# A change to a kernel

A Trainium2 kernel in raw Bass. Each change is traced through the code before it is run; then its result is given, and at the end why.

## The inputs

The reference program's inputs, by name, type and shape:

~~~text
x: float32 [8, 128, 512]
itok_B_0_23: int32 [8]
condB_coeffs: float32 [8]
L0_cond_W: float32 [512, 512]
L0_cond_b: float32 [512]
L0_cond_lora_As: float32 [32, 512, 16]
L0_cond_lora_Bs: float32 [32, 16, 512]
L0_attn_Wq: float32 [512, 4096]
L0_attn_Wk: float32 [512, 1024]
L0_attn_Wv: float32 [512, 1024]
L0_attn_Wo: float32 [4096, 512]
L0_attn_bo: float32 [512]
L0_ffn_gate_w: float32 [513, 3]
L0_ffn_gate_b: float32 [3]
L0_ffn_w1: float32 [3, 512, 512]
L0_ffn_b1: float32 [3, 512]
L0_ffn_w2: float32 [3, 512, 512]
L0_ffn_b2: float32 [3, 512]
~~~

## The kernel

This version passes the check below. Parts that the changes do not touch are left out, as marked.

~~~python
from contextlib import ExitStack
import concourse.bass as bass
from concourse import mybir
ALU = mybir.AluOpType
ACT = mybir.ActivationFunctionType
F32 = mybir.dt.float32
F32R = mybir.dt.float32r
I32 = mybir.dt.int32
AX_X = mybir.AxisListType.X
P = 128
B = 8
C = 512
KT = C // P
NG = 8
REP = 4
R = 16
LORA_SCALE = 2.0
NE = 3
VISION = int(P * 0.3)
ITEMS = NG * B
WA = C + 2 * P
HEADS = REP + 1
MASKED = -1e30
LOOP_FROM, LOOP_TO, UNROLL = 4, 56, 4
STEPS = ITEMS + 4
PREP_AT = ITEMS - 4
UNITS = [(0, 0), (1, 0), (0, 1), (1, 1), (2, 0), (2, 1)]
def live(m):
    return not isinstance(m, int) or 0 <= m < ITEMS
def reached(eng, sem, value):
    if not isinstance(value, int) or value > 0:
        eng.wait_ge(sem, value)
def tiles_in(n):
    j = 2 * (n - ITEMS - 1) if isinstance(n, int) else -1
    return (j, j + 1) if j >= 0 else ()
def steps(eng, step):
    for n in range(LOOP_FROM):
        step(n, n % UNROLL)
    with eng.Fori(LOOP_FROM // UNROLL, LOOP_TO // UNROLL, 1) as i:
        for u in range(UNROLL):
            step(i * UNROLL + u, u)
    for n in range(LOOP_TO, STEPS):
        step(n, n % UNROLL)
def adaln_attention_moe(nc, x, itok, coeffs, W, bias, lora_As, lora_Bs, Wq, Wk, Wv, Wo, bo,
                        gate_w, gate_b, w1, b1, w2, b2,
                        c_cos, c_sin, c_mask, c_ident, c_lora, c_mean, c_first, out):
    with ExitStack() as ctx:
        place = [16512]
        def sb(name, cols, dt=F32, at=None):
            start = place[0] if at is None else at
            if at is None:
                place[0] += (cols * 4 + 31) // 32 * 32
            return nc.alloc_sbuf_tensor_at(name, [P, cols], dt, offset=start)
        acc = sb("acc", B * C)
# ... lines 55 to 79 left out
        at_qkT = place[0]
        qkT = sb("qkT", HEADS * P)
        at_v = place[0]
        v_hi, v_lo = sb("v_hi", 4 * P, F32R), sb("v_lo", 4 * P, F32R)
        at_probs = place[0]
        probs = sb("probs", C)
        pT_hi, pT_lo = sb("pT_hi", C, F32R), sb("pT_lo", C, F32R)
        oT_hi, oT_lo = sb("oT_hi", C, F32R), sb("oT_lo", C, F32R)
        cos_t, sin_t = sb("cos_t", HEADS * P), sb("sin_t", HEADS * P)
        mask = sb("mask", P)
        neg_max, row_sum, row_inv = sb("neg_max", 8), sb("row_sum", 8), sb("row_inv", 8)
        at_cond = place[0]
        xT_hi, xT_lo = sb("xT_hi", KT * B * P, F32R), sb("xT_lo", KT * B * P, F32R)
        bo_bc = sb("bo_bc", C)
        W_sb = sb("W_sb", KT * C, at=at_wa + 4 * 4 * WA)
        u_hi = sb("u_hi", B * P, F32R, at=at_wa + 4 * 14 * WA)
        u_lo = sb("u_lo", B * P, F32R, at=at_wa + 4 * 4 * WA + 4 * KT * C)
        WT_hi = sb("WT_hi", KT * C, F32R, at=at_wo + 4 * 4 * C)
        WT_lo = sb("WT_lo", KT * C, F32R, at=at_wo + 4 * 12 * C)
        la_raw = sb("la_raw", B * KT * R, at=at_qkT)
        la_hi, la_lo = (sb(f"la_{i}", B * KT * R, F32R, at=at_v + 4 * i * C) for i in range(2))
        lb_raw = sb("lb_raw", C, at=at_probs)
        u_f = sb("u_f", B * P, at=at_probs + 4 * C)
        lb_hi, lb_lo = (sb(f"lb_{i}", C, F32R, at=at_probs + 4 * (3 + i) * C) for i in range(2))
        h2T_hi = sb("h2T_hi", KT * B * P, F32R, at=at_cond)
        h2T_lo = sb("h2T_lo", KT * B * P, F32R, at=at_cond + 4 * KT * B * P)
        square, even, low = ([sb(f"{name}{q}", C, at=at_hT + 4 * C * (2 * i + q)) for q in range(2)]
                             for i, name in enumerate(("square", "even", "low")))
        h2 = [sb(f"h2_{q}", C, at=at_cond + 8 * KT * B * P + 4 * C * q) for q in range(2)]
        h2_of = lambda r: h2[r % 2]
        late = [at_hT + 4 * C * 6]
        def sb_late(name, cols, dt=F32):
            late[0] += cols * 4
            assert late[0] <= at_cond
            return sb(name, cols, dt, at=late[0] - cols * 4)
# ... lines 115 to 118 left out
        psum = ctx.enter_context(nc.psum_tensor("psum", [P, 8 * 512], F32))
        def bank(i, lo=0, hi=512):
            return psum[:, i * 512 + lo:i * 512 + hi]
        Q_BANK, KV_BANK, T_BANK, H2_BANK, S_BANK, PT_BANK, PV_BANK, Y_BANK = range(8)
        DOWN_BANKS = (S_BANK, PT_BANK, T_BANK, H2_BANK)
        KT_AT = 2 * P
        def sem(name):
            return ctx.enter_context(nc.semaphore(name))
        s_x, s_W, s_lora = [sem(f"s_x{i}") for i in range(4)], sem("s_W"), sem("s_lora")
        s_ident, s_small, s_const = sem("s_ident"), sem("s_small"), sem("s_const")
        s_issue, s_b2, s_bias, s_lora_hl = sem("s_issue"), sem("s_b2"), sem("s_bias"), sem("s_lora_hl")
        s_raw_a = [sem("s_raw_a0"), sem("s_raw_a1")]
        s_raw_o = [sem("s_raw_o0"), sem("s_raw_o1")]
        s_wa_hi, s_wa_lo, s_wo_hi, s_wo_lo = sem("s_wa_hi"), sem("s_wa_lo"), sem("s_wo_hi"), sem("s_wo_lo")
        s_tr, s_tr_hi, s_tr_lo = sem("s_tr"), sem("s_tr_hi"), sem("s_tr_lo")
        s_u, s_uT, s_cond, s_hT, s_acc0 = sem("s_u"), sem("s_uT"), sem("s_cond"), sem("s_hT"), sem("s_acc0")
        s_prep0, s_gate = sem("s_prep0"), sem("s_gate")
        s_hs_hi, s_hs_lo, s_qkv, s_v_hi, s_v_lo = (sem("s_hs_hi"), sem("s_hs_lo"), sem("s_qkv"),
                                                   sem("s_v_hi"), sem("s_v_lo"))
        s_rot, s_qk, s_T, s_qkT, s_S = sem("s_rot"), sem("s_qk"), sem("s_T"), sem("s_qkT"), sem("s_S")
        s_masked, s_max, s_exp, s_inv, s_probs = (sem("s_masked"), sem("s_max"), sem("s_exp"),
                                                   sem("s_inv"), sem("s_probs"))
        s_PT, s_pT_hi, s_pT_lo = sem("s_PT"), sem("s_pT_hi"), sem("s_pT_lo")
        s_PV, s_oT_hi, s_oT_lo = sem("s_PV"), sem("s_oT_hi"), sem("s_oT_lo")
        s_Y, s_acc = sem("s_Y"), sem("s_acc")
        s_square, s_quad, s_even, s_poly, s_abs = (sem("s_square"), sem("s_quad"), sem("s_even"),
                                                   sem("s_poly"), sem("s_abs"))
        s_h2T, s_h2_hi, s_h2_lo, s_logit = sem("s_h2T"), sem("s_h2_hi"), sem("s_h2_lo"), sem("s_logit")
        s_gmax, s_gexp, s_rank, s_pick, s_link = (sem("s_gmax"), sem("s_gexp"), sem("s_rank"),
                                                  sem("s_pick"), sem("s_link"))
        s_up, s_act, s_a_hi, s_a_lo, s_down, s_moe = (sem("s_up"), sem("s_act"), sem("s_a_hi"),
                                                      sem("s_a_lo"), sem("s_down"), sem("s_moe"))
        s_gate_mm, s_gate_T = sem("s_gate_mm"), sem("s_gate_T")
        s_out = sem("s_out")
        s_link_pool = sem("s_link_pool")
        N_SMALL, N_CONST = 3, 9
        EXPERT0 = 4 * NG
        def load_a(eng, c, slot):
            reached(eng, s_wa_lo, c - 1)
            eng.sem_inc(s_issue, 1)
            to = raw_a[:, slot * WA:(slot + 1) * WA]
            if isinstance(c, int) and c >= EXPERT0:
                e, k = divmod(c - EXPERT0, KT)
                eng.dma_start(to[:, 0:C], w1[e, k * P:(k + 1) * P, :]).then_inc(s_raw_a[slot], 48)
                return
            rows, g = bass.ds((c & 3) * P, P), (c >> 2) & 7
            eng.dma_start(to[:, 0:C], Wq[rows, bass.ds(g * C, C)]).then_inc(s_raw_a[slot], 16)
            eng.dma_start(to[:, C:C + P], Wk[rows, bass.ds(g * P, P)]).then_inc(s_raw_a[slot], 16)
            eng.dma_start(to[:, C + P:WA], Wv[rows, bass.ds(g * P, P)]).then_inc(s_raw_a[slot], 16)
        def load_o(eng, c, slot):
            reached(eng, s_wo_lo, c - 1)
            eng.sem_inc(s_issue, 1)
            if isinstance(c, int) and c >= EXPERT0:
                e, k = divmod(c - EXPERT0, KT)
                src = w2[e, k * P:(k + 1) * P, :]
            else:
                src = Wo[bass.ds(c * P, P), :]
            eng.dma_start(raw_o[:, slot * C:(slot + 1) * C], src).then_inc(s_raw_o[slot], 16)
        def a_cols(c):
            return C if isinstance(c, int) and c >= EXPERT0 else WA
        def split_a_hi(c, slot):
            n = a_cols(c)
            nc.scalar.wait_ge(s_raw_a[slot], 24 * (c - slot) + 48)
            nc.scalar.copy(wa_hi[:, bass.ds((c & 7) * WA, n)],
                           raw_a[:, slot * WA:slot * WA + n]).then_inc(s_wa_hi, 1)
        def split_o_hi(c, slot):
            nc.scalar.wait_ge(s_raw_o[slot], 8 * (c - slot) + 16)
            nc.scalar.copy(wo_hi[:, bass.ds((c & 7) * C, C)],
                           raw_o[:, slot * C:(slot + 1) * C]).then_inc(s_wo_hi, 1)
        def split_a_lo(c, slot):
            n = a_cols(c)
            nc.gpsimd.wait_ge(s_wa_hi, c + 1)
            at = bass.ds((c & 7) * WA, n)
            nc.gpsimd.tensor_tensor(wa_lo[:, at], raw_a[:, slot * WA:slot * WA + n],
                                    wa_hi[:, at].bitcast(F32), ALU.subtract).then_inc(s_wa_lo, 1)
        def split_o_lo(c, slot):
            nc.gpsimd.wait_ge(s_wo_hi, c + 1)
            at = bass.ds((c & 7) * C, C)
            nc.gpsimd.tensor_tensor(wo_lo[:, at], raw_o[:, slot * C:(slot + 1) * C],
                                    wo_hi[:, at].bitcast(F32), ALU.subtract).then_inc(s_wo_lo, 1)
        def chunk_a(n):
            return (n >> 1) + 4
        def chunk_o(n):
            return ((n - 3) >> 1) + 4
# ... lines 203 to 208 left out
        PIECES = [(o, half) for half in range(2) for o in range(KT)]
        TURNS = [("x", b) for b in range(4)] + [("W", o) for o in range(4)] + [("x", b) for b in range(4, 8)]
        TURN_BANK = [0, 1, 2, 3, 4, 5, 6, 7, 6, 7, 6, 7]
        def turned(i, part):
            what, j = TURNS[i]
            if what == "x":
                return xT_v[part][:, :, j, :], bank(TURN_BANK[i]).rearrange("p (k t) -> p k t", k=KT)
            return (WT_hi, WT_lo)[part][:, j * C:(j + 1) * C], bank(TURN_BANK[i])
        def piece_bank(j):
            return j if j < 4 else Y_BANK if j % 2 == 0 else H2_BANK
        h2T_v = [t[:].rearrange("p (k b t) -> p k b t", k=KT, b=B) for t in (h2T_hi, h2T_lo)]
        cols = [0]
        def vec(n):
            cols[0] += n
            return router[:, cols[0] - n:cols[0]]
# ... lines 224 to 232 left out
        def over_e(v):
            return v.unsqueeze(2).to_broadcast([P, B, NE])
        def over_b(v):
            return v.unsqueeze(1).to_broadcast([P, B, NE])
        block = ctx.enter_context(nc.Block())
        @block.sync
        def _(sp):
            for i in range(4):
                sp.dma_start(acc[:, 2 * i * C:(2 * i + 2) * C].rearrange("p (b c) -> p b c", c=C),
                             x[2 * i:2 * i + 2].rearrange("b t c -> t b c")).then_inc(s_x[i], 16)
            for r in range(B):
                slot = sp.value_load(itok.unsqueeze(0)[:, r:r + 1], min_val=0, max_val=lora_As.shape[0] - 1)
                sp.dma_start(la_raw[:, r * KT * R:(r + 1) * KT * R],
                             lora_As[bass.ds(slot, 1)].rearrange("a (p c) r -> p (a c r)", c=KT)).then_inc(s_lora, 16)
                sp.dma_start(lb_raw[r * R:(r + 1) * R, :],
                             lora_Bs[bass.ds(slot, 1)].rearrange("a r o -> (a r) o")).then_inc(s_lora, 16)
            load_a(sp, 0, 0)
            load_a(sp, 1, 1)
            for to, src in (
                    (cos_t[:], c_cos), (sin_t[:], c_sin), (mask[:], c_mask), (bo_bc[:], bo.partition_broadcast(P)),
                    (coef[:], coeffs.partition_broadcast(P)), (mean_w[:], c_mean), (first_row[:], c_first),
                    (gate_ratio[:], gate_w[C].partition_broadcast(P)), (gate_bias[:], gate_b.partition_broadcast(P))):
                sp.dma_start(to, src).then_inc(s_const, 16)
            for c in range(2, 4):
                load_a(sp, c, c % 2)
            for c in range(4):
                load_o(sp, c, c % 2)
            def step(n, u):
                if isinstance(n, int) and n >= ITEMS:
                    load_a(sp, EXPERT0 + 4 + n - ITEMS, n % 2)
                elif u % 2 == 0:
                    load_a(sp, chunk_a(n), u // 2)
                if u % 2 == 1 and (not isinstance(n, int) or n >= 3):
                    load_o(sp, chunk_o(n), 1 - u // 2)
            steps(sp, step)
            for load, c in ((load_o, 37), (load_a, 40), (load_a, 41), (load_o, 38), (load_o, 39), (load_o, 40),
                            (load_o, 41), (load_a, 42), (load_a, 43), (load_o, 42), (load_o, 43)):
                load(sp, c, c % 2)
            for r in range(B):
                sp.wait_ge(s_moe, 16 + r + 1)
                sp.dma_start(out[r], acc[:, r * C:(r + 1) * C]).then_inc(s_out, 16)
            sp.wait_ge(s_out, 16 * B)
        @block.scalar
        def _(act):
            act.dma_start(ident[:], c_ident).then_inc(s_ident, 16)
            act.dma_start(W_sb[:].rearrange("p (o i) -> p o i", o=KT),
                          W.rearrange("(o p) i -> p o i", p=P)).then_inc(s_W, 16)
            for to, src in (
                    (bias_rows[0:KT, :], bias.rearrange("(k p) -> k p", p=P)), (lora_pick[:], c_lora),
                    (bias_rows[KT:KT + NE * KT, :], b1.rearrange("e (k p) -> (e k) p", p=P))):
                act.dma_start(to, src).then_inc(s_small, 16)
            def turn(i):
                act.wait_ge(s_tr, i + 1)
                act.copy(*turned(i, 0)).then_inc(s_tr_hi, 1)
            def cond_out(j):
                o, half = PIECES[j]
                act.wait_ge(s_cond, j + 1)
                act.activation(hT_v[:, 4 * half:4 * half + 4, o, :],
                               bank(piece_bank(j)).rearrange("p (b t) -> p b t", b=4),
                               ACT.Identity, bias=bias_col[:, o:o + 1]).then_inc(s_hT, 1)
            for i in range(8):
                turn(i)
            for c in range(2):
                split_a_hi(c, c % 2)
            for i in range(8, 10):
                turn(i)
            act.wait_ge(s_bias, 2)
            for j in range(4):
                cond_out(j)
            for i in range(10, 12):
                turn(i)
            for c in range(2, 4):
                split_a_hi(c, c % 2)
            def stage_h(m, u):
                reached(act, s_qkv, m - 1)
                if isinstance(m, int) and m in (0, 4):
                    act.wait_ge(s_hT, m + 4)
                act.copy(hs_hi[:, u % 2 * C:(u % 2 + 1) * C], hT[:, bass.ds((m & 7) * C, C)]).then_inc(s_hs_hi, 1)
            stage_h(0, 0)
            for c in range(4):
                split_o_hi(c, c % 2)
            act.wait_ge(s_const, 16 * N_CONST)
            def step(n, u):
                if live(n - 3):
                    act.wait_ge(s_PV, n - 2)
                    reached(act, s_Y, n - 3)
                    act.copy(oT_hi[:], bank(PV_BANK)).then_inc(s_oT_hi, 1)
                if live(n - 1):
                    act.wait_ge(s_T, n)
                    reached(act, s_S, n - 1)
                    act.copy(qkT[:, 0:C], bank(T_BANK))
                    act.copy(qkT[:, C:], bank(KV_BANK, KT_AT, KT_AT + P)).then_inc(s_qkT, 1)
                if isinstance(n, int) and PREP_AT + 1 < n:
                    h2T_evacuate(n - PREP_AT - 2)
                if live(n + 1):
                    stage_h(n + 1, u + 1)
                if isinstance(n, int) and n >= ITEMS:
                    split_a_hi(EXPERT0 + 4 + n - ITEMS, n % 2)
                elif u % 2 == 0:
                    split_a_hi(chunk_a(n), u // 2)
                if isinstance(n, int) and n == STEPS - 1:
                    act.wait_ge(s_Y, ITEMS)
                if u % 2 == 1 and (not isinstance(n, int) or n >= 3):
                    split_o_hi(chunk_o(n), 1 - u // 2)
                if live(n):
                    act.wait_ge(s_qkv, n + 1)
                    reached(act, s_PV, n - 3)
                    act.copy(v_hi[:, u * P:(u + 1) * P], bank(KV_BANK, P, 2 * P)).then_inc(s_v_hi, 1)
                if live(n - 2):
                    act.wait_ge(s_PT, n - 1)
                    reached(act, s_PV, n - 2)
                    act.copy(pT_hi[:], bank(PT_BANK)).then_inc(s_pT_hi, 1)
                if isinstance(n, int) and n == 0:
                    cond_out(4)
                    cond_out(5)
                if isinstance(n, int) and PREP_AT <= n:
                    terms(n - PREP_AT)
                if live(n - 1):
                    act.wait_ge(s_max, n)
                    q = (u + 1) % 2
                    for r in range(REP):
                        col = q * REP + r
                        ins = act.activation(probs[:, r * P:(r + 1) * P], probs[:, r * P:(r + 1) * P], ACT.Exp,
                                             bias=neg_max[:, col:col + 1], accum_out=row_sum[:, col:col + 1])
                    ins.then_inc(s_exp, 1)
                if isinstance(n, int) and n in (1, 2):
                    cond_out(5 + n)
                for j in tiles_in(n - 1):
                    expert(j)
            def terms(r):
                q = r % 2
                act.wait_ge(s_acc, ITEMS - B + r + 1)
                reached(act, s_poly, r - 1)
                act.wait_ge(s_hs_lo, PREP_AT + 2)
                act.activation(square[q][:], acc[:, r * C:(r + 1) * C], ACT.Square).then_inc(s_square, 1)
                reached(act, s_h2T, r - 1)
                reached(act, s_abs, r - 1)
                act.wait_ge(s_square, r + 1)
                for to, i in ((h2_of(r), 5), (even[q], 4), (low[q], 0)):
                    act.activation(to[:], square[q][:], ACT.Identity,
                                   scale=coef[:, i + 2:i + 3], bias=coef[:, i:i + 1]).then_inc(s_quad, 1)
            def h2T_evacuate(r):
                act.wait_ge(s_h2T, r + 1)
                act.copy(h2T_v[0][:, :, r, :], bank(H2_BANK).rearrange("p (k t) -> p k t", k=KT)).then_inc(s_h2_hi, 1)
                act.activation(magnitude[:], h2_of(r)[:], ACT.Abs, accum_out=rs[:, r:r + 1]).then_inc(s_abs, 1)
            def gate_evacuate(half):
                act.wait_ge(s_gate_mm, half + 1)
                act.copy(gate_T[0:8, half * C:(half + 1) * C], bank(PV_BANK)[0:8]).then_inc(s_gate_T, 1)
            def expert(j):
                e, f = UNITS[j // 4][0], j % 4
                act.wait_ge(s_up, j + 1)
                reached(act, s_a_hi, j - 1)
                reached(act, s_a_lo, j - 1)
                func = (ACT.Tanh, ACT.Gelu, ACT.Silu)[e]
                act.activation(a_f[:, j % 2 * C:(j % 2 + 1) * C], bank(j % 2), func,
                               bias=bias_col[:, KT + e * KT + f:KT + e * KT + f + 1]).then_inc(s_act, 1)
# ... lines 389 to 411 left out
        def _(dve):
            links = [0]
            def link(ins):
                links[0] += 1
                ins.then_inc(s_link, 1)
                dve.wait_ge(s_link, links[0])
            dve.memset(gate_raw[:], 0.0).then_inc(s_prep0, 1)
            def turn(i):
                dve.wait_ge(s_tr_hi, i + 1)
                to, bank_i = turned(i, 1)
                dve.tensor_tensor(to, bank_i, turned(i, 0)[0].bitcast(F32), ALU.subtract).then_inc(s_tr_lo, 1)
            for i in range(8):
                turn(i)
# ... lines 425 to 428 left out
            dve.tensor_tensor(la_v[1], la_raw_v, la_v[0].bitcast(F32), ALU.subtract)
            dve.tensor_tensor(lb_lo[:], lb_raw[:], lb_hi[:].bitcast(F32), ALU.subtract).then_inc(s_lora_hl, 1)
            dve.wait_ge(s_bias, 1)
            dve.tensor_copy(bias_col[:], bank(5, 0, KT + NE * KT)).then_inc(s_bias, 1)
            dve.wait_ge(s_small, 16 * N_SMALL)
            def own_adapter(half):
                dve.wait_ge(s_u, half + 1)
                at = slice(half * C, (half + 1) * C)
                link(dve.tensor_tensor(u_f[:, at].rearrange("p (b t) -> p b t", b=4),
                                       bank(4 + half).rearrange("p (b t) -> p b t", b=4),
                                       lora_pick[:, 4 * half:4 * half + 4].unsqueeze(2).to_broadcast([P, 4, P]),
                                       ALU.mult))
                link(dve.tensor_copy(u_hi[:, at], u_f[:, at]))
                dve.tensor_tensor(u_lo[:, at], u_f[:, at], u_hi[:, at].bitcast(F32), ALU.subtract).then_inc(s_uT, 1)
            own_adapter(0)
            for i in range(8, 12):
                turn(i)
            own_adapter(1)
            dve.wait_ge(s_gate, 16)
            gate_hl_v = gate_hl[:].rearrange("p (k s n) -> p k s n", k=KT, s=2)
            gate_v = gate_raw[:].rearrange("p (k n) -> p k n", k=KT)
            link(dve.tensor_copy(gate_hl_v[:, :, 0, :], gate_v))
            dve.tensor_tensor(gate_hl_v[:, :, 1, :], gate_v, gate_hl_v[:, :, 0, :].bitcast(F32), ALU.subtract)
            def stage_h(m, u):
                dve.wait_ge(s_hs_hi, m + 1)
                dve.tensor_tensor(hs_lo[:, u % 2 * C:(u % 2 + 1) * C], hT[:, bass.ds((m & 7) * C, C)],
                                  hs_hi[:, u % 2 * C:(u % 2 + 1) * C].bitcast(F32), ALU.subtract).then_inc(s_hs_lo, 1)
            stage_h(0, 0)
            dve.wait_ge(s_const, 16 * N_CONST)
            def step(n, u):
                if live(n - 4):
                    dve.wait_ge(s_Y, n - 3)
                    if isinstance(n, int) and n == 4:
                        dve.wait_ge(s_acc0, 1)
                    row = acc[:, bass.ds(((n - 4) & 7) * C, C)]
                    dve.tensor_tensor(row, bank(Y_BANK), row, ALU.add).then_inc(s_acc, 1)
                if live(n - 3):
                    dve.wait_ge(s_oT_hi, n - 2)
                    dve.tensor_tensor(oT_lo[:], bank(PV_BANK), oT_hi[:].bitcast(F32), ALU.subtract).then_inc(s_oT_lo, 1)
                if live(n - 2):
                    q = u % 2
                    dve.wait_ge(s_exp, n - 1)
                    reached(dve, s_probs, n - 3)
                    dve.reciprocal(row_inv[:, q * REP:(q + 1) * REP], row_sum[:, q * REP:(q + 1) * REP]).then_inc(s_inv, 1)
                if isinstance(n, int) and PREP_AT + 1 < n:
                    h2T_evacuate(n - PREP_AT - 2)
                if live(n + 1):
                    stage_h(n + 1, u + 1)
                if live(n):
                    dve.wait_ge(s_v_hi, n + 1)
                    dve.tensor_tensor(v_lo[:, u * P:(u + 1) * P], bank(KV_BANK, P, 2 * P),
                                      v_hi[:, u * P:(u + 1) * P].bitcast(F32), ALU.subtract).then_inc(s_v_lo, 1)
                    reached(dve, s_qk, n)
                    dve.tensor_tensor(rot_c[:], psum[:, 0:HEADS * P], cos_t[:], ALU.mult)
                    dve.tensor_tensor(rot_s[:].rearrange("p (m two) -> p m two", two=2), swap,
                                      sin_t[:].rearrange("p (m two) -> p m two", two=2), ALU.mult).then_inc(s_rot, 1)
                if live(n - 2):
                    dve.wait_ge(s_pT_hi, n - 1)
                    dve.tensor_tensor(pT_lo[:], bank(PT_BANK), pT_hi[:].bitcast(F32), ALU.subtract).then_inc(s_pT_lo, 1)
                if live(n - 1):
                    q = (u + 1) % 2
                    dve.wait_ge(s_S, n)
                    reached(dve, s_PT, n - 1)
                    scores = probs[:].rearrange("p (r s) -> p r s", r=REP)
                    dve.tensor_tensor(scores, bank(S_BANK).rearrange("p (r s) -> p r s", r=REP),
                                      mask[:].unsqueeze(1).to_broadcast([P, REP, P]), ALU.add).then_inc(s_masked, 1)
                    dve.wait_ge(s_masked, n)
                    reached(dve, s_exp, n - 2)
                    dve.tensor_reduce(neg_max[:, q * REP:(q + 1) * REP], scores, AX_X, ALU.max,
                                      negate=True).then_inc(s_max, 1)
                if isinstance(n, int) and PREP_AT < n:
                    both_halves(n - PREP_AT - 1)
                if isinstance(n, int) and PREP_AT <= n:
                    odd_half(n - PREP_AT)
                for j in tiles_in(n - 1):
                    expert_hi(j)
            def odd_half(r):
                q, to = r % 2, h2_of(r)[:]
                dve.wait_ge(s_quad, 3 * r + 1)
                link(dve.tensor_tensor(to, to, square[q][:], ALU.mult))
                link(dve.scalar_tensor_tensor(out=to, in0=to, scalar=coef[:, 3:4], in1=square[q][:],
                                              op0=ALU.add, op1=ALU.mult))
                link(dve.scalar_tensor_tensor(out=to, in0=to, scalar=coef[:, 1:2], in1=acc[:, r * C:(r + 1) * C],
                                              op0=ALU.add, op1=ALU.mult))
            def both_halves(r):
                to = h2_of(r)[:]
                dve.wait_ge(s_even, r + 1)
                dve.tensor_tensor(to, to, even[r % 2][:], ALU.add).then_inc(s_poly, 1)
            def h2T_evacuate(r):
                dve.wait_ge(s_h2_hi, r + 1)
                dve.tensor_tensor(h2T_v[1][:, :, r, :], bank(H2_BANK).rearrange("p (k t) -> p k t", k=KT),
                                  h2T_v[0][:, :, r, :].bitcast(F32), ALU.subtract).then_inc(s_h2_lo, 1)
            def expert_hi(j):
                dve.wait_ge(s_act, j + 1)
                reached(dve, s_down, 4 * (j // 4 - 1))
                dve.tensor_copy(a_hl[j // 4 % 2][0][:, j % 4 * C:(j % 4 + 1) * C], a_f[:, j % 2 * C:(j % 2 + 1) * C]).then_inc(s_a_hi, 1)
            def route():
# ... lines 526 to 558 left out
                tt(g_t3, g_t3, g_rank[:, 0], ALU.add)
                dve.tensor_scalar(g_rank[:, 1], g_t3, -1.0, 1.0, ALU.mult, ALU.add).then_inc(s_rank, 1)
                tt(g_den, g_top, g_snd, ALU.add)
                link(dve.tensor_scalar(g_den, g_den, 1e-8, None, ALU.add))
# ... lines 563 to 570 left out
            def add_bias(j):
                e, r = UNITS[j // 4][0], 4 * UNITS[j // 4][1] + j % 4
                row = acc[:, r * C:(r + 1) * C]
                link(dve.scalar_tensor_tensor(out=row, in0=b2_bc[:, e * C:(e + 1) * C],
                                              scalar=chosen[:, r * NE + e:r * NE + e + 1], in1=row,
                                              op0=ALU.mult, op1=ALU.add))
            def add_expert(j):
                e, r = UNITS[j // 4][0], 4 * UNITS[j // 4][1] + j % 4
                row = acc[:, r * C:(r + 1) * C]
                dve.wait_ge(s_down, j + 1)
                dve.scalar_tensor_tensor(out=row, in0=bank(DOWN_BANKS[j % 4]),
                                         scalar=chosen[:, r * NE + e:r * NE + e + 1], in1=row,
                                         op0=ALU.mult, op1=ALU.add).then_inc(s_moe, 1)
                dve.wait_ge(s_moe, j + 1)
            steps(dve, step)
# ... lines 586 to 600 left out
                        expert_hi(4 * (i + 2) + t)
        @block.gpsimd
        def _(pool):
            pool.wait_ge(s_prep0, 1)
            pool.dma_start(gate_raw[:].rearrange("p (k n) -> p k n", k=KT)[:, :, 0:NE],
                           gate_w[0:C].rearrange("(k p) n -> p k n", p=P)).then_inc(s_gate, 16)
            pool.dma_start(b2_bc[:], b2.rearrange("e c -> (e c)").partition_broadcast(P)).then_inc(s_b2, 16)
            for c in range(4):
                split_a_lo(c, c % 2)
            pool.wait_ge(s_const, 16 * N_CONST)
            pool.wait_ge(s_tr, len(TURNS))
            acc_v = acc[:].rearrange("p (b c) -> p b c", b=B)
            pool.tensor_tensor(acc_v, acc_v, bo_bc[:].unsqueeze(1).to_broadcast([P, B, C]), ALU.add).then_inc(s_acc0, 1)
            for c in range(4):
                split_o_lo(c, c % 2)
            def step(n, u):
                if live(n - 2):
                    q = u % 2
                    pool.wait_ge(s_inv, n - 1)
                    v = probs[:].rearrange("p (r s) -> p r s", r=REP)
                    pool.tensor_tensor(v, v, row_inv[:, q * REP:(q + 1) * REP].unsqueeze(2).to_broadcast([P, REP, P]),
                                       ALU.mult).then_inc(s_probs, 1)
                if isinstance(n, int) and PREP_AT < n:
                    even_half(n - PREP_AT - 1)
                if live(n):
                    pool.wait_ge(s_rot, n + 1)
                    reached(pool, s_T, n)
                    pool.tensor_tensor(qk[:], rot_c[:], rot_s[:], ALU.add).then_inc(s_qk, 1)
                if isinstance(n, int) and n >= ITEMS:
                    split_a_lo(EXPERT0 + 4 + n - ITEMS, n % 2)
                elif u % 2 == 0:
                    split_a_lo(chunk_a(n), u // 2)
                if u % 2 == 1 and (not isinstance(n, int) or n >= 3):
                    split_o_lo(chunk_o(n), 1 - u // 2)
                for j in tiles_in(n - 1):
                    expert_lo(j)
            def even_half(r):
                to, y = even[r % 2][:], square[r % 2][:]
                pool.wait_ge(s_quad, 3 * r + 3)
                pool.tensor_tensor(to, to, y, ALU.mult).then_inc(s_link_pool, 1)
                pool.wait_ge(s_link_pool, 2 * r + 1)
                pool.tensor_tensor(to, to, y, ALU.mult).then_inc(s_link_pool, 1)
                pool.wait_ge(s_link_pool, 2 * r + 2)
                pool.tensor_tensor(to, to, low[r % 2][:], ALU.add).then_inc(s_even, 1)
            def expert_lo(j):
                pool.wait_ge(s_a_hi, j + 1)
                a_hi, a_lo = a_hl[j // 4 % 2]
                at = slice(j % 4 * C, (j % 4 + 1) * C)
                pool.tensor_tensor(a_lo[:, at], a_f[:, j % 2 * C:(j % 2 + 1) * C],
                                   a_hi[:, at].bitcast(F32), ALU.subtract).then_inc(s_a_lo, 1)
            steps(pool, step)
# ... lines 652 to 666 left out
        def _(pe):
            def three(to, pairs, first=True, last=True):
                for i, (s_h, s_l, m_h, m_l) in enumerate(pairs):
                    pe.matmul(to, s_h, m_h, start=first and i == 0, stop=False)
                    pe.matmul(to, s_h, m_l, start=False, stop=False)
                    ins = pe.matmul(to, s_l, m_h, start=False, stop=last and i == len(pairs) - 1)
                return ins
            def turn(i):
                what, j = TURNS[i]
                if what == "x":
                    pe.wait_ge(s_x[j // 2], 16)
                else:
                    pe.wait_ge(s_W, 16)
                if i >= 8:
                    pe.wait_ge(s_tr_lo, i - 1)
                for k in range(KT):
                    src = x_v[:, j, k, :] if what == "x" else W_v[:, k, j, :]
                    ins = pe.transpose(bank(TURN_BANK[i], k * P, (k + 1) * P), src, ident[:])
                ins.then_inc(s_tr, 1)
            def x_half(k, half):
                at = slice(k * B * P + half * C, k * B * P + (half + 1) * C)
                return xT_hi[:, at], xT_lo[:, at]
            def adapters(half):
                ins = three(bank(4 + half), [(la_hi[:, k * P:(k + 1) * P], la_lo[:, k * P:(k + 1) * P], *x_half(k, half))
                                             for k in range(KT)])
                ins.then_inc(s_u, 1)
            def cond_base(j):
                o, half = PIECES[j]
                w = [slice(k * C + o * P, k * C + (o + 1) * P) for k in range(KT)]
                three(bank(piece_bank(j)), [(WT_hi[:, w[k]], WT_lo[:, w[k]], *x_half(k, half)) for k in range(KT)],
                      last=False)
            def cond_lora(j):
                o, half = PIECES[j]
                pe.wait_ge(s_uT, half + 1)
                at = slice(half * C, (half + 1) * C)
                three(bank(piece_bank(j)), [(lb_hi[:, o * P:(o + 1) * P], lb_lo[:, o * P:(o + 1) * P],
                                             u_hi[:, at], u_lo[:, at])], first=False).then_inc(s_cond, 1)
            def cond_piece(j):
                pe.wait_ge(s_hT, j - 1)
                cond_base(j)
                cond_lora(j)
            pe.wait_ge(s_ident, 16)
            for i in range(8):
                turn(i)
            pe.wait_ge(s_tr_lo, 8)
            for j in range(4):
                cond_base(j)
            pe.wait_ge(s_small, 16 * N_SMALL)
            n_bias = KT + NE * KT
            pe.transpose(bank(5, 0, n_bias), bias_rows[0:n_bias, :], ident[0:n_bias, 0:n_bias]).then_inc(s_bias, 1)
            pe.wait_ge(s_lora_hl, 1)
            adapters(0)
            turn(8)
            turn(9)
            for j in range(4):
                cond_lora(j)
            turn(10)
            turn(11)
            pe.wait_ge(s_tr_lo, 12)
            pe.wait_ge(s_bias, 2)
            adapters(1)
            pe.wait_ge(s_const, 16 * N_CONST)
            def transposes(m, u):
                pe.wait_ge(s_qk, m + 1)
                for r in range(HEADS):
                    to = bank(T_BANK, r * P, (r + 1) * P) if r < REP else bank(KV_BANK, KT_AT, KT_AT + P)
                    ins = pe.transpose(to, qk[:, r * P:(r + 1) * P], ident[:])
                ins.then_inc(s_T, 1)
            def project(n, u):
                pe.wait_ge(s_hs_lo, n + 1)
                pe.wait_ge(s_wa_lo, (n >> 3) * 4 + 4)
                q = u % 2 * C
                half = ((n >> 3) & 1) * (4 * WA)
                h = [(hs_hi[:, q + k * P:q + (k + 1) * P], hs_lo[:, q + k * P:q + (k + 1) * P]) for k in range(KT)]
                three(bank(Q_BANK), [(*h[k], wa_hi[:, bass.ds(half + k * WA, C)], wa_lo[:, bass.ds(half + k * WA, C)])
                                     for k in range(KT)])
                reached(pe, s_qkT, n)
                three(bank(KV_BANK, 0, 2 * P),
                      [(*h[k], wa_hi[:, bass.ds(half + k * WA + C, 2 * P)],
                        wa_lo[:, bass.ds(half + k * WA + C, 2 * P)]) for k in range(KT)]).then_inc(s_qkv, 1)
            def probs_transposes(m):
                pe.wait_ge(s_probs, m + 1)
                reached(pe, s_pT_lo, m)
                for r in range(REP):
                    ins = pe.transpose(bank(PT_BANK, r * P, (r + 1) * P), probs[:, r * P:(r + 1) * P], ident[:])
                ins.then_inc(s_PT, 1)
            def scores(m):
                pe.wait_ge(s_qkT, m + 1)
                reached(pe, s_masked, m)
                for r in range(REP):
                    ins = pe.matmul(bank(S_BANK, r * P, (r + 1) * P), qkT[:, r * P:(r + 1) * P],
                                    qkT[:, C:C + P], start=True, stop=True)
                ins.then_inc(s_S, 1)
            def output(m):
                pe.wait_ge(s_oT_lo, m + 1)
                pe.wait_ge(s_wo_lo, (m >> 3) * 4 + 4)
                reached(pe, s_acc, m)
                half = ((m >> 3) & 1) * (4 * C)
                three(bank(Y_BANK), [(oT_hi[:, r * P:(r + 1) * P], oT_lo[:, r * P:(r + 1) * P],
                                      wo_hi[:, bass.ds(half + r * C, C)], wo_lo[:, bass.ds(half + r * C, C)])
                                     for r in range(REP)]).then_inc(s_Y, 1)
            def values(m, u):
                pe.wait_ge(s_pT_lo, m + 1)
                reached(pe, s_oT_lo, m)
                v = slice(u % 4 * P, (u % 4 + 1) * P)
                three(bank(PV_BANK), [(v_hi[:, v], v_lo[:, v], pT_hi[:], pT_lo[:])]).then_inc(s_PV, 1)
            def h2_transposes(r):
                h2 = h2_of(r)
                pe.wait_ge(s_poly, r + 1)
                reached(pe, s_h2_lo, r)
                for k in range(KT):
                    ins = pe.transpose(bank(H2_BANK, k * P, (k + 1) * P), h2[:, k * P:(k + 1) * P], ident[:])
                ins.then_inc(s_h2T, 1)
            def step(n, u):
                if live(n - 1):
                    transposes(n - 1, u)
                if live(n):
                    project(n, u)
                if live(n - 2):
                    probs_transposes(n - 2)
                if live(n - 1):
                    scores(n - 1)
                if isinstance(n, int) and n < 3:
                    for j in ((4, 5), (6,), (7,))[n]:
                        cond_piece(j)
                if live(n - 3):
                    output(n - 3)
                if live(n - 2):
                    values(n - 2, u + 2)
                if isinstance(n, int) and PREP_AT < n:
                    h2_transposes(n - PREP_AT - 1)
                for j in tiles_in(n):
                    up(j)
            def gate_products(half):
                pe.wait_ge(s_h2_lo, 4 * half + 4)
                reached(pe, s_gate_T, half)
                for k in range(KT):
                    at = slice(k * B * P + half * C, k * B * P + (half + 1) * C)
                    pe.matmul(bank(PV_BANK)[0:8], gate_hl[:, 8 * k:8 * k + 8], h2T_hi[:, at], start=(k == 0), stop=False)
                    ins = pe.matmul(bank(PV_BANK)[0:8], gate_hl[:, 8 * k:8 * k + 8], h2T_lo[:, at],
                                    start=False, stop=(k == KT - 1))
                ins.then_inc(s_gate_mm, 1)
            def up(j):
                (e, half), f = UNITS[j // 4], j % 4
                pe.wait_ge(s_h2_lo, 4 * half + 4)
                pe.wait_ge(s_wa_lo, EXPERT0 + 4 * e + 4)
                reached(pe, s_act, j - 1)
                w = [(e % 2 * 4 + k) * WA + f * P for k in range(KT)]
                h = [k * B * P + half * C for k in range(KT)]
                three(bank(j % 2), [(wa_hi[:, w[k]:w[k] + P], wa_lo[:, w[k]:w[k] + P],
                                     h2T_hi[:, h[k]:h[k] + C], h2T_lo[:, h[k]:h[k] + C])
                                    for k in range(KT)]).then_inc(s_up, 1)
            def down(j):
                i, t = j // 4, j % 4
                e = UNITS[i][0]
                pe.wait_ge(s_a_lo, 4 * i + 4)
                pe.wait_ge(s_wo_lo, EXPERT0 + 4 * e + 4)
                reached(pe, s_moe, j - 3)
                a_hi, a_lo = a_hl[i % 2]
                a = [f * C + t * P for f in range(KT)]
                w = [(e % 2 * 4 + f) * C for f in range(KT)]
                three(bank(DOWN_BANKS[j % 4]), [(a_hi[:, a[f]:a[f] + P], a_lo[:, a[f]:a[f] + P],
                                              wo_hi[:, w[f]:w[f] + C], wo_lo[:, w[f]:w[f] + C])
                                             for f in range(KT)]).then_inc(s_down, 1)
            steps(pe, step)
            gate_products(0)
            up(6)
            h2_transposes(7)
            up(7)
            gate_products(1)
            down(0)
            pe.wait_ge(s_gate_T, 2)
            for r in range(B):
                pe.transpose(bank(PV_BANK, 8 * r, 8 * r + 8), gate_T[0:8, r * P:(r + 1) * P], ident[0:8, 0:8])
            pe.wait_ge(s_abs, B)
# ... lines 842 to 853 left out
_INS = ['x', 'itok_B_0_23', 'condB_coeffs', 'L0_cond_W', 'L0_cond_b', 'L0_cond_lora_As', 'L0_cond_lora_Bs',
# ... lines 855 to 875 left out
def kernel(**inputs):
    import numpy as np
    import concourse.bacc as bacc
    from concourse.bass_utils import run_bass_kernel_spmd
    nc = bacc.Bacc("TRN2", target_bir_lowering=False, num_devices=1)
    arrays = {f"in_{name}": np.ascontiguousarray(inputs[name]) for name in _INS} | constants()
    args = [nc.dram_tensor(name, a.shape, mybir.dt.from_np(a.dtype), kind="ExternalInput").ap()
            for name, a in arrays.items()]
    out = nc.dram_tensor("out", (B, P, C), F32, kind="ExternalOutput").ap()
    adaln_attention_moe(nc, *args, out)
    r = run_bass_kernel_spmd(nc, [arrays], core_ids=[0])
    return r.results[0]["out"]
~~~

## The check

Each version is built for the chip and then run in the instruction-level simulator with its race detector on. The run must end, and the outputs must be finite and agree with the reference within bounds. A version can fail by a data race, a semaphore race, a deadlock, NaN or inf, wrong values, a read of memory that it has not written, or a refusal by the build. The simulator fills memory that was never written with NaN and refuses most reads of bytes that still belong to an earlier tile.

## Change 1, to the kernel above

~~~diff
--- before.py
+++ after.py
@@ -96,9 +96,8 @@
         u_lo = sb("u_lo", B * P, F32R, at=at_wa + 4 * 4 * WA + 4 * KT * C)
         WT_hi = sb("WT_hi", KT * C, F32R, at=at_wo + 4 * 4 * C)
         WT_lo = sb("WT_lo", KT * C, F32R, at=at_wo + 4 * 12 * C)
-        la_raw = sb("la_raw", B * KT * R, at=at_qkT)
-        la_hi, la_lo = (sb(f"la_{i}", B * KT * R, F32R, at=at_v + 4 * i * C) for i in range(2))
-        lb_raw = sb("lb_raw", C, at=at_probs)
+        la_raw, lb_raw = sb("la_raw", B * KT * R, at=at_v), sb("lb_raw", C, at=at_v + 4 * C)
+        la_hi, la_lo = sb("la_hi", B * KT * R, F32R, at=at_qkT), sb("la_lo", B * KT * R, F32R, at=at_probs)
         u_f = sb("u_f", B * P, at=at_probs + 4 * C)
         lb_hi, lb_lo = (sb(f"lb_{i}", C, F32R, at=at_probs + 4 * (3 + i) * C) for i in range(2))
         h2T_hi = sb("h2T_hi", KT * B * P, F32R, at=at_cond)
@@ -125,7 +124,7 @@
         def sem(name):
             return ctx.enter_context(nc.semaphore(name))
         s_x, s_W, s_lora = [sem(f"s_x{i}") for i in range(4)], sem("s_W"), sem("s_lora")
-        s_ident, s_small, s_const = sem("s_ident"), sem("s_small"), sem("s_const")
+        s_ident, s_small, s_const, s_late = sem("s_ident"), sem("s_small"), sem("s_const"), sem("s_late")
         s_issue, s_b2, s_bias, s_lora_hl = sem("s_issue"), sem("s_b2"), sem("s_bias"), sem("s_lora_hl")
         s_raw_a = [sem("s_raw_a0"), sem("s_raw_a1")]
         s_raw_o = [sem("s_raw_o0"), sem("s_raw_o1")]
@@ -151,11 +150,12 @@
         s_gate_mm, s_gate_T = sem("s_gate_mm"), sem("s_gate_T")
         s_out = sem("s_out")
         s_link_pool = sem("s_link_pool")
-        N_SMALL, N_CONST = 3, 9
+        N_SMALL, N_CONST, N_LATE = 3, 4, 5
         EXPERT0 = 4 * NG
         def load_a(eng, c, slot):
-            reached(eng, s_wa_lo, c - 1)
-            eng.sem_inc(s_issue, 1)
+            if not isinstance(c, int) or c >= 2:
+                eng.wait_ge(s_wa_lo, c - 1)
+                eng.sem_inc(s_issue, 1)
             to = raw_a[:, slot * WA:(slot + 1) * WA]
             if isinstance(c, int) and c >= EXPERT0:
                 e, k = divmod(c - EXPERT0, KT)
@@ -166,8 +166,9 @@
             eng.dma_start(to[:, C:C + P], Wk[rows, bass.ds(g * P, P)]).then_inc(s_raw_a[slot], 16)
             eng.dma_start(to[:, C + P:WA], Wv[rows, bass.ds(g * P, P)]).then_inc(s_raw_a[slot], 16)
         def load_o(eng, c, slot):
-            reached(eng, s_wo_lo, c - 1)
-            eng.sem_inc(s_issue, 1)
+            if not isinstance(c, int) or c >= 2:
+                eng.wait_ge(s_wo_lo, c - 1)
+                eng.sem_inc(s_issue, 1)
             if isinstance(c, int) and c >= EXPERT0:
                 e, k = divmod(c - EXPERT0, KT)
                 src = w2[e, k * P:(k + 1) * P, :]
@@ -246,22 +247,21 @@
                              lora_As[bass.ds(slot, 1)].rearrange("a (p c) r -> p (a c r)", c=KT)).then_inc(s_lora, 16)
                 sp.dma_start(lb_raw[r * R:(r + 1) * R, :],
                              lora_Bs[bass.ds(slot, 1)].rearrange("a r o -> (a r) o")).then_inc(s_lora, 16)
-            load_a(sp, 0, 0)
-            load_a(sp, 1, 1)
+            load_a(sp, 2, 0)
+            load_a(sp, 3, 1)
+            load_o(sp, 0, 0)
+            load_o(sp, 1, 1)
             for to, src in (
-                    (cos_t[:], c_cos), (sin_t[:], c_sin), (mask[:], c_mask), (bo_bc[:], bo.partition_broadcast(P)),
                     (coef[:], coeffs.partition_broadcast(P)), (mean_w[:], c_mean), (first_row[:], c_first),
                     (gate_ratio[:], gate_w[C].partition_broadcast(P)), (gate_bias[:], gate_b.partition_broadcast(P))):
-                sp.dma_start(to, src).then_inc(s_const, 16)
-            for c in range(2, 4):
-                load_a(sp, c, c % 2)
-            for c in range(4):
-                load_o(sp, c, c % 2)
+                sp.dma_start(to, src).then_inc(s_late, 16)
             def step(n, u):
                 if isinstance(n, int) and n >= ITEMS:
                     load_a(sp, EXPERT0 + 4 + n - ITEMS, n % 2)
                 elif u % 2 == 0:
                     load_a(sp, chunk_a(n), u // 2)
+                if isinstance(n, int) and n < 2:
+                    load_o(sp, n + 2, n)
                 if u % 2 == 1 and (not isinstance(n, int) or n >= 3):
                     load_o(sp, chunk_o(n), 1 - u // 2)
             steps(sp, step)
@@ -292,6 +292,11 @@
                                ACT.Identity, bias=bias_col[:, o:o + 1]).then_inc(s_hT, 1)
             for i in range(8):
                 turn(i)
+            load_a(act, 0, 0)
+            load_a(act, 1, 1)
+            for to, src in ((cos_t[:], c_cos), (sin_t[:], c_sin), (mask[:], c_mask),
+                            (bo_bc[:], bo.partition_broadcast(P))):
+                act.dma_start(to, src).then_inc(s_const, 16)
             for c in range(2):
                 split_a_hi(c, c % 2)
             for i in range(8, 10):
@@ -299,19 +304,16 @@
             act.wait_ge(s_bias, 2)
             for j in range(4):
                 cond_out(j)
-            for i in range(10, 12):
-                turn(i)
-            for c in range(2, 4):
-                split_a_hi(c, c % 2)
             def stage_h(m, u):
                 reached(act, s_qkv, m - 1)
                 if isinstance(m, int) and m in (0, 4):
                     act.wait_ge(s_hT, m + 4)
                 act.copy(hs_hi[:, u % 2 * C:(u % 2 + 1) * C], hT[:, bass.ds((m & 7) * C, C)]).then_inc(s_hs_hi, 1)
             stage_h(0, 0)
-            for c in range(4):
-                split_o_hi(c, c % 2)
-            act.wait_ge(s_const, 16 * N_CONST)
+            for c in range(2, 4):
+                split_a_hi(c, c % 2)
+            for i in range(10, 12):
+                turn(i)
             def step(n, u):
                 if live(n - 3):
                     act.wait_ge(s_PV, n - 2)
@@ -345,6 +347,8 @@
                 if isinstance(n, int) and n == 0:
                     cond_out(4)
                     cond_out(5)
+                    split_o_hi(0, 0)
+                    split_o_hi(1, 1)
                 if isinstance(n, int) and PREP_AT <= n:
                     terms(n - PREP_AT)
                 if live(n - 1):
@@ -357,10 +361,13 @@
                     ins.then_inc(s_exp, 1)
                 if isinstance(n, int) and n in (1, 2):
                     cond_out(5 + n)
+                    split_o_hi(1 + n, (1 + n) % 2)
                 for j in tiles_in(n - 1):
                     expert(j)
             def terms(r):
                 q = r % 2
+                if r == 0:
+                    act.wait_ge(s_late, 16 * N_LATE)
                 act.wait_ge(s_acc, ITEMS - B + r + 1)
                 reached(act, s_poly, r - 1)
                 act.wait_ge(s_hs_lo, PREP_AT + 2)
@@ -441,9 +448,8 @@
                 link(dve.tensor_copy(u_hi[:, at], u_f[:, at]))
                 dve.tensor_tensor(u_lo[:, at], u_f[:, at], u_hi[:, at].bitcast(F32), ALU.subtract).then_inc(s_uT, 1)
             own_adapter(0)
-            for i in range(8, 12):
-                turn(i)
-            own_adapter(1)
+            turn(8)
+            turn(9)
             dve.wait_ge(s_gate, 16)
             gate_hl_v = gate_hl[:].rearrange("p (k s n) -> p k s n", k=KT, s=2)
             gate_v = gate_raw[:].rearrange("p (k n) -> p k n", k=KT)
@@ -454,12 +460,15 @@
                 dve.tensor_tensor(hs_lo[:, u % 2 * C:(u % 2 + 1) * C], hT[:, bass.ds((m & 7) * C, C)],
                                   hs_hi[:, u % 2 * C:(u % 2 + 1) * C].bitcast(F32), ALU.subtract).then_inc(s_hs_lo, 1)
             stage_h(0, 0)
+            turn(10)
+            turn(11)
+            own_adapter(1)
             dve.wait_ge(s_const, 16 * N_CONST)
             def step(n, u):
                 if live(n - 4):
                     dve.wait_ge(s_Y, n - 3)
                     if isinstance(n, int) and n == 4:
-                        dve.wait_ge(s_acc0, 1)
+                        dve.wait_ge(s_acc0, 4)
                     row = acc[:, bass.ds(((n - 4) & 7) * C, C)]
                     dve.tensor_tensor(row, bank(Y_BANK), row, ALU.add).then_inc(s_acc, 1)
                 if live(n - 3):
@@ -504,6 +513,8 @@
                     expert_hi(j)
             def odd_half(r):
                 q, to = r % 2, h2_of(r)[:]
+                if r == 0:
+                    dve.wait_ge(s_late, 16 * N_LATE)
                 dve.wait_ge(s_quad, 3 * r + 1)
                 link(dve.tensor_tensor(to, to, square[q][:], ALU.mult))
                 link(dve.scalar_tensor_tensor(out=to, in0=to, scalar=coef[:, 3:4], in1=square[q][:],
@@ -607,12 +618,12 @@
             pool.dma_start(b2_bc[:], b2.rearrange("e c -> (e c)").partition_broadcast(P)).then_inc(s_b2, 16)
             for c in range(4):
                 split_a_lo(c, c % 2)
-            pool.wait_ge(s_const, 16 * N_CONST)
-            pool.wait_ge(s_tr, len(TURNS))
-            acc_v = acc[:].rearrange("p (b c) -> p b c", b=B)
-            pool.tensor_tensor(acc_v, acc_v, bo_bc[:].unsqueeze(1).to_broadcast([P, B, C]), ALU.add).then_inc(s_acc0, 1)
-            for c in range(4):
-                split_o_lo(c, c % 2)
+            def add_bo(n):
+                pool.wait_ge(s_const, 16 * N_CONST)
+                pool.wait_ge(s_tr, len(TURNS))
+                rows = acc[:, 2 * n * C:(2 * n + 2) * C].rearrange("p (b c) -> p b c", b=2)
+                pool.tensor_tensor(rows, rows, bo_bc[:].unsqueeze(1).to_broadcast([P, 2, C]),
+                                   ALU.add).then_inc(s_acc0, 1)
             def step(n, u):
                 if live(n - 2):
                     q = u % 2
@@ -632,6 +643,10 @@
                     split_a_lo(chunk_a(n), u // 2)
                 if u % 2 == 1 and (not isinstance(n, int) or n >= 3):
                     split_o_lo(chunk_o(n), 1 - u // 2)
+                if isinstance(n, int) and n < 4:
+                    for c in ((0, 1), (2,), (3,), ())[n]:
+                        split_o_lo(c, c % 2)
+                    add_bo(n)
                 for j in tiles_in(n - 1):
                     expert_lo(j)
             def even_half(r):
@@ -722,10 +737,6 @@
                 cond_lora(j)
             turn(10)
             turn(11)
-            pe.wait_ge(s_tr_lo, 12)
-            pe.wait_ge(s_bias, 2)
-            adapters(1)
-            pe.wait_ge(s_const, 16 * N_CONST)
             def transposes(m, u):
                 pe.wait_ge(s_qk, m + 1)
                 for r in range(HEADS):
@@ -786,6 +797,10 @@
                     probs_transposes(n - 2)
                 if live(n - 1):
                     scores(n - 1)
+                if isinstance(n, int) and n == 0:
+                    pe.wait_ge(s_tr_lo, len(TURNS))
+                    pe.wait_ge(s_bias, 2)
+                    adapters(1)
                 if isinstance(n, int) and n < 3:
                     for j in ((4, 5), (6,), (7,))[n]:
                         cond_piece(j)
@@ -829,6 +844,7 @@
                                               wo_hi[:, w[f]:w[f] + C], wo_lo[:, w[f]:w[f] + C])
                                              for f in range(KT)]).then_inc(s_down, 1)
             steps(pe, step)
+            pe.wait_ge(s_late, 16 * N_LATE)
             gate_products(0)
             up(6)
             h2_transposes(7)
~~~

### Trace

1. Hunks in order.
 - Buffers: la_raw moves to at_v and lb_raw to at_v+4*C; la_hi moves to at_qkT, la_lo to at_probs.
 - Semaphores: s_late is new. N_CONST goes 9→4 and N_LATE is 5.
 - load_a/load_o: no wait and no s_issue increment for c<2.
 - SP: loads a2, a3, o0, o1, then five late constants; o2 and o3 go into steps 0 and 1.
 - ACT: issues a0, a1 and four constants. stage_h(0) and the a2/a3 splits go before turns 10–11. split_o_hi 0–3 moves into steps 0–2. terms(0) waits s_late.
 - DVE: turns 10–11 and own_adapter(1) go after stage_h(0). The s_acc0 wait becomes 4. odd_half(0) waits s_late.
 - Pool: the bo add is cut into four add_bo(n), and split_o_lo 0–3 moves into steps 0–2.
 - PE: adapters(1) and its waits go into step 0 after project(0). The s_const wait leaves; an s_late wait comes after the steps.

2. Overlays. la_raw is 8*4*16 = 512 columns, exactly v_hi; lb_raw's 512 columns are exactly v_lo. la_hi takes 512 of qkT's 640 columns, and la_lo takes the 512 of probs. u_f still covers pT_hi/pT_lo, and lb_hi/lb_lo still cover oT_hi/oT_lo. No total grows.

3. Is la_raw still needed when v_hi is first written? ACT step 0 waits `s_qkv, n + 1` = 1, which comes from project(0). PE passed `pe.wait_ge(s_lora_hl, 1)` before that, and the increment sits on the last DVE split of the raw adapters. v_lo follows v_hi. The raw buffers are therefore dead by then. Lines 425–428 are left out, but they sit in front of that increment on DVE.

4. Does adapters(1), now late, lose la_hi or la_lo? qkT is first written by ACT in step 1 after `act.wait_ge(s_T, n)` with n=1; s_T comes from transposes(0) in PE step 1, behind adapters(1) in step 0. probs is first written by DVE in step 1 after s_S≥1, later still on PE. The Trainium skill states that MATMULs start and complete in program order, so both overwrites come after the reads. The old place of la_hi, v_hi, would have been hit in step 0; the new one is not.

5. Other overlays around the delay. u_f is read by own_adapter(1) before s_uT=2; ACT writes pT_hi in step 2 after s_PT≥1, and PE passed s_uT≥2 in step 0. oT_hi (over lb_hi) is written in ACT step 3 after s_PV≥1; values(0) follows cond_piece(7) in PE step 2. WT_hi occupies wo_hi chunks 4–7: split_o_hi(4) is in ACT step 3, behind the same s_PV wait. W_sb spans columns 3072–5120 of the wa region and u_lo 5120–6144; chunk 6 (4608–5376) is split in step 4, after s_PV≥2, past every cond_lora. u_hi in wa_lo chunks 6–7 follows through s_wa_hi.

6. PSUM. adapters(1) writes bank 5, whose bias columns DVE has read (`s_bias, 2` waited). cond_piece(4) uses bank 7, last used by turn 11, and `s_tr_lo, len(TURNS)` precedes it. cond_piece(5) uses bank 3 after s_hT≥4. project(0) writes banks 0 and 1; s_hs_lo≥1 comes through ACT's stage_h(0), after cond_out(0..3). output(0) writes bank 7 after s_oT_lo≥1, which is behind ACT's cond_out(6) through oT_hi of step 3. No two engines meet in a bank there.

7. Can the prologue lock? ACT: turns 0–7, loads a0/a1, splits 0/1. SP's load_a(2) waits s_wa_lo≥1 and load_a(3) waits 2, which Pool gives after those splits. ACT then does turns 8–9, cond_out 0–3 (PE cond_lora after own_adapter(0)), stage_h(0), splits 2/3, turns 10–11. PE's turns 10 and 11 need s_tr_lo 9 and 10, from DVE turns 8 and 9. project(0) needs s_hs_lo 1 and s_wa_lo 4: both available. adapters(1) needs s_tr_lo 12 from DVE turns 10–11, which precede own_adapter(1)'s wait for s_u 2. No cycle.

8. Steps 0–3. SP step 0 issues a4 (s_wa_lo≥3), then o2 (s_wo_lo≥1). Pool step 0 does split_a_lo(4), fed by that a4, then split_o_lo(0) and (1), fed by ACT after cond_out(5). cond_out(5) needs PE step 0 and s_uT 2, not SP's o2. SP step 1 issues o3 (s_wo_lo≥2); ACT step 2 needs a5, issued in SP step 2 after that. ACT step 1 ends with split_o_hi(2), target 8*2+16 = 32, fed by o2. Pool step 2's split_o_lo(3) needs ACT's end of step 2, which needs s_max 2, PE scores(1) and s_probs 1; Pool gave s_probs at the start of step 2. PE output(0) in step 3 needs s_wo_lo 4, now available. SP step 3's o4 needs s_wo_lo 3. All progress.

9. Shared counters over two queues. s_raw_a[0] gets 48 from ACT's a0, then 48 from SP's a2. SP passes s_wa_lo≥1 first, which follows the wait for 48 in split_a_hi(0), so the target 96 cannot mix. Slot 1 behaves alike (s_wa_lo≥2). s_issue is incremented by SP alone and no printed line waits on it. s_const reaches 64 and s_late 80, and each is waited at its full total.

10. bo addition. `isinstance(n, int) and n == 4` looks protective, but LOOP_FROM is 4, so step 4 runs inside Fori with a register n and the s_acc0 wait is never emitted. Does DVE then race add_bo? In the earlier order, s_wo_lo≥4 covered the single add. Now s_wo_lo=4 falls in Pool step 2, before add_bo(2) and add_bo(3).

11. Following step 10 row by row. At n=4 DVE touches row 0 after s_Y≥1, from output(0) in PE step 3, past transposes(2) with s_qk≥3. That increment is in Pool step 2, after add_bo(0) and add_bo(1): rows 0–3. n=5, 6, 7 touch rows 1, 2, 3. At n=8, row 4 follows output(4) in PE step 7, past transposes(6) with s_qk≥7, in Pool step 6. add_bo(2) and add_bo(3) ran in Pool steps 2 and 3. Each Pool core works in order, and the Trainium skill puts an instruction's completion at all eight cores with their writes drained, so the later s_qk covers the earlier add. Every row is ordered without the missing wait. The x transposes are closed by `s_tr, len(TURNS)`, and bo_bc by s_const.

12. Constants whose waits left. cos_t, sin_t and mask are read by DVE after s_const 64. ACT and DVE read coef only after their s_late waits at r==0. PE reads no constant of the late group in its printed steps and waits s_late after them. Lines 389–411, 526–600 and 842–853 are left out, but they follow those waits on their own engines. Pool's tail (652–666) is left out; nothing is concluded from it.

13. Weighing. The riskiest access is DVE's read-modify-write of acc rows without a live s_acc0 wait; s_qk through PE closes it. Next is adapters(1) reading la_lo under probs, closed by s_S. No cycle, miscount or unwritten read came out of the printed lines. The forecast is a pass, with some doubt left for the hidden lines.

Verdict before the run: it passes the check (chance of passing: 86 in 100).

### Result

The version passed the check.

## Why change 1 passed

A near version failed with a data race:

~~~text
RaceCondition: Single-core race (core 0)
WRITE(v_hi_79) without proper synchronization with prior op READ(la_0_101) which is PE instruction #147, but this WRITE is only synchronized with PE instructions through #145.
Prior Instruction I-2655 :  PE Matmult out=[dt.float32@psum_set+2560:[[4096, 128], [1, 512]]] in=[dt.float32r@xT_lo_93_set+512:[[4096, 128], [1, 512]], dt.float32r@la_0_101_set:[[512, 128], [1, 128]]] start_tensor_calc=False stop_tensor_calc=False tile_size=(128, 128) tile_position=(0, 0) 
Current Instruction I-579 : ACT TensorCopy wait:S[s_qkv]>=1 out=[dt.float32r@v_hi_79_set:[[512, 128], [1, 128]]] in=[dt.float32@psum_set+640:[[4096, 128], [1, 128]]]  update:S[s_v_hi]++1
~~~

From that version to this one:

~~~diff
--- before.py
+++ after.py
@@ -97,7 +97,6 @@
         WT_hi = sb("WT_hi", KT * C, F32R, at=at_wo + 4 * 4 * C)
         WT_lo = sb("WT_lo", KT * C, F32R, at=at_wo + 4 * 12 * C)
-        la_raw = sb("la_raw", B * KT * R, at=at_qkT)
-        la_hi, la_lo = (sb(f"la_{i}", B * KT * R, F32R, at=at_v + 4 * i * C) for i in range(2))
-        lb_raw = sb("lb_raw", C, at=at_probs)
+        la_raw, lb_raw = sb("la_raw", B * KT * R, at=at_v), sb("lb_raw", C, at=at_v + 4 * C)
+        la_hi, la_lo = sb("la_hi", B * KT * R, F32R, at=at_qkT), sb("la_lo", B * KT * R, F32R, at=at_probs)
         u_f = sb("u_f", B * P, at=at_probs + 4 * C)
         lb_hi, lb_lo = (sb(f"lb_{i}", C, F32R, at=at_probs + 4 * (3 + i) * C) for i in range(2))
~~~

The easiest place to break is `adapters(1)`, which the change moves into PE step 0, after `project(0)`. In the kernel before the change the old overlay of la_hi and la_lo on v_hi and v_lo was safe, because `adapters(1)` stood before `steps(pe, step)` and so before any `s_qkv` increment.

The near version keeps that overlay. ACT's v_hi copy waits only for `S[s_qkv]>=1`, which `project(0)` gives. The message says this covers PE through #145, while #147 still reads la_0. Its moving operand xT_lo+512 marks half 1, k 0, so it belongs to `adapters(1)`.

The passing lines put la_hi at at_qkT and la_lo at at_probs. qkT is first written in ACT step 1 after `act.wait_ge(s_T, n)`, probs in DVE step 1 after `dve.wait_ge(s_S, n)`. Both increments come from PE step 1, behind `adapters(1)`. The raw tiles now under v_hi and v_lo are dead once PE passes `pe.wait_ge(s_lora_hl, 1)`, ahead of `project(0)`.

The rule: a wait covers PE work only up to the instruction that increments. The message shows it; the Trainium skill adds that matmuls complete in program order. A chip run is not run.

The trace in hindsight. The forecast was right. Step 4 decided it: "The old place of la_hi, v_hi, would have been hit in step 0" is the pair that the near version's message names. No step's conclusion is false here, but step 12 lists all of lines 526–600 as left out, while lines 559–562 and 571–585 are printed. Recounted: la_raw 512 columns, qkT 640, s_const 64, s_late 80, s_raw_a slot 0 target 96; the `n == 4` wait is indeed never emitted, since step 4 lies in the Fori. The pass settles, for the race detector only, the doubt of steps 10 and 11 about acc rows. Step 3 leans in part on left-out lines 425 to 428, step 5 on the unprinted bases of wa and wo, and step 12 on the hidden tails.

To carry over. When a reader of overlaid scratch is moved later on its engine, recheck each new owner's first write: the semaphore it waits on must be incremented after the moved reads, not by the block now in front of them.
